# A change to a kernel

A Trainium2 kernel in raw Bass. Each change is traced through the code before it is run; then its result is given, and at the end why.

## The inputs

From the reference program:

~~~python
kernel_name = 'mk_cond_seq_d2_seqx_r4_d72e26'
~~~

The reference program's inputs, by name, type and shape:

~~~text
x: float32 [32, 256, 256]
cond_2048: float32 [32, 512]
mask_BxS_ff1: float32 [32, 256]
mask_BxS_ik0: int32 [32, 256]
L0_cond_norm_w: float32 [256]
L0_cond_norm_b: float32 [256]
L0_cond_q_w: float32 [256, 256]
L0_cond_q_b: float32 [256]
L0_cond_k_w: float32 [256, 256]
L0_cond_k_b: float32 [256]
L0_cond_v_w: float32 [256, 256]
L0_cond_v_b: float32 [256]
L0_cond_emb_w: float32 [512, 512]
L0_cond_emb_b: float32 [512]
L0_cond_sb_norm_w: float32 [256]
L0_cond_sb_norm_b: float32 [256]
L0_cond_out_w: float32 [256, 256]
L0_cond_out_b: float32 [256]
L1_cond_norm_scale: float32 [256]
L1_cond_norm_bias: float32 [256]
L1_cond_Wq: float32 [256, 256]
L1_cond_bq: float32 [256]
L1_cond_Wk: float32 [256, 256]
L1_cond_bk: float32 [256]
L1_cond_Wv: float32 [256, 256]
L1_cond_bv: float32 [256]
L1_cond_film_emb_W: float32 [512, 512]
L1_cond_film_emb_b: float32 [512]
L1_cond_film_norm_scale: float32 [256]
L1_cond_film_norm_bias: float32 [256]
L1_cond_film_out_W: float32 [256, 256]
L1_cond_film_out_b: float32 [256]
~~~

## The kernel

This version passes the check below. Parts that the changes do not touch are left out, as marked.

~~~python
from contextlib import ExitStack
import numpy as np
import concourse.bass as bass
from concourse import mybir
F32 = mybir.dt.float32
F32R = mybir.dt.float32r
I32 = mybir.dt.int32
ALU = mybir.AluOpType
ACT = mybir.ActivationFunctionType
AX = mybir.AxisListType
B = 32
T = 256
D = 256
# ... lines 14 to 21 left out
LOADS = (4, 2, 1, 5)
# ... lines 23 to 34 left out
def kernel_body(nc, x, cond, mask_f, mask_i, weights, emb, cols, rows, ident_d, diag_d, fill, out):
    md = nc.dram_tensor("mask_parts", (B, 2, T), F32, kind="Internal").ap()
    nd = nc.dram_tensor("key_mask", (B, T), F32, kind="Internal").ap()
    yd = nc.dram_tensor("y_normed", (B, 128, 2, D), F32, kind="Internal").ap()
    with ExitStack() as ctx:
        def sb(name, shape, dt=F32, scope=ctx):
            return scope.enter_context(nc.sbuf_tensor("sb_" + name, shape, dt))
        def sem(name):
            return ctx.enter_context(nc.semaphore(name))
        psT = [ctx.enter_context(nc.psum_tensor(f"psT{i}", [128, 1024], F32)) for i in range(2)]
        psMM = ctx.enter_context(nc.psum_tensor("psM", [128, 1024], F32))
        psM = [psMM[:, 512 * i:512 * i + 512] for i in range(2)]
        psY = ctx.enter_context(nc.psum_tensor("psY", [128, 512], F32))
        psX = ctx.enter_context(nc.psum_tensor("psX", [128, 512], F32))
        Woh = [sb(f"Woh{l}", [128, 2, D]) for l in range(2)]
        Wol = [sb(f"Wol{l}", [128, 2, D]) for l in range(2)]
        W0h, W0l = sb("W0h", [128, 3, 2, D]), sb("W0l", [128, 3, 2, D])
        W1h, W1l = sb("W1h", [128, 3, 2, D]), sb("W1l", [128, 3, 2, D])
        with ExitStack() as first:
            heads_of = [[sb(f"{c}s{i}", [128, 8, T], scope=first) for c in "QK"] for i in range(RING)]
# ... lines 55 to 57 left out
        ident = sb("ident", [128, 128])
        xt = [sb(f"xt{i}", [128, 2, D]) for i in range(2)]
        xn = sb("xn", [128, 2, D])
        xT = sb("xT", [128, 2, T])
        xT2 = sb("xT2", [128, 2, T])
        qp = [sb(f"qp{i}", [128, 2, 2, T]) for i in range(2)]
        yT = [sb(f"yT{i}", [128, 4, T]) for i in range(2)]
        yr = sb("yr", [128, 2, D])
        Yn = [sb(f"Yn{i}", [128, 2, D]) for i in range(2)]
        rb = sb("rb", [128, 5, D])
        ob0, qb1, vb1, ob1 = (rb[:, r:r + 1, :].to_broadcast([128, 2, D]) for r in range(1, 5))
        vbx = sb("vbx", [128, D])
# ... lines 70 to 82 left out
        ph = sb("ph", [128, 2])
        bq = sb("bq", [128, 8])
        col = sb("col", [128, 2, 18])
        cT = sb("cT", [128, 4, B])
        FA = sb("FA", [128, 2, 2, B])
        FB = sb("FB", [128, 2, 2, B])
        kT = sb("kT", [128, 2, B])
        mT = sb("mT", [128, 2, B])
        diag = sb("diag", [128, 128])
        BD = sb("BD", [128, 4, 136])
        qm = sb("qm", [128, 2 * H])
        kx = sb("kx", [128, 2])
        ksum = sb("ksum", [128, 2])
        kd2 = sb("kd2", [128, 2])
        kb = sb("kb", [128, 2, 2])
        xTl = [sb(f"xTl{i}", [128, 2, T]) for i in range(2)]
        with ExitStack() as first:
            EW = sb("EW", [128, 2, 4, 2 * D], scope=first)
        with ExitStack() as first:
            P = [sb(f"P{i}", [128, 1024], scope=first) for i in range(4)]
        last = [sb(f"w{i}", [128, 2, T]) for i in range(8)]
        with ExitStack() as first:
            W0 = sb("W0", [128, 3, 2, D], scope=first)
            W1 = sb("W1", [128, 3, 2, D], scope=first)
            Wo = [sb(f"Wo{l}", [128, 2, D], scope=first) for l in range(2)]
            cond_sb = sb("cond", [B, 2 * D], scope=first)
            tc = sb("tc", [128, 4, B], scope=first)
# ... lines 110 to 115 stand in the diff
        own = [sb(f"u{i}", [128, 2, T]) for i in range(13)]
        W = [[w[:, n, :, :] for n in range(3)] + [Wo[l][:, :, :]] for l, w in enumerate((W0, W1))]
        units = [u[:, :, :] for u in own + later + last]
        def unit():
            return units.pop(0)
        y0 = [unit() for _ in range(3)]
        xr = [unit() for _ in range(3)]
        xb = [unit() for _ in range(2)]
        ub, th = ([[unit() for _ in range(2)], None] for _ in range(2))
        hb = [[unit(), None], None]
        x1 = [unit() for _ in range(7)]
        hb[0][1] = unit()
        hh, hl = ([[unit() for _ in range(2)], None] for _ in range(2))
        kr = [unit() for _ in range(2)]
        km, ke, ken = (unit() for _ in range(3))
        tq, vk, kn, qe, yn = ([unit() for _ in range(2)] for _ in range(5))
        ub[1], th[1], hb[1], hh[1], hl[1] = ([unit() for _ in range(2)] for _ in range(5))
        ob = unit()
        R = [psT[0][:, 0:512], psT[0][:, 512:1024], psT[1][:, 0:512], psT[1][:, 512:1024],
             psM[0][:, :], psM[1][:, :], psY[:, :], psX[:, :]]
        r_v, r_q, r_kt, r_f0, r_f1, r_k, r_tr = (
            R[b].rearrange("p (k t) -> p k t", k=2) for b in (0, 2, 3, 4, 5, 6, 7))
        r_qt, r_o0, r_kv, r_o1 = r_q, r_f1, r_k, r_f0
        apart = {("q", 0): R[0], ("k", 0): R[1], ("v", 0): R[2], ("q", 1): R[3], ("v", 1): R[1]}
        def home(what, n):
            return apart.get((what, n), psX[:, :])
        s_ld = [sem(f"s_ld{i}") for i in range(4)]
        s_x = [sem(f"s_x{i}") for i in range(2)]
        s_st, s_rs, s_xn, s_xtr, s_xT, s_xl = (sem(f"s_{n}") for n in ("st", "rs", "xn", "xtr", "xT", "xl"))
        s_w0, s_w1 = sem("s_w0"), sem("s_w1")
        s_lw = [sem(f"s_lw{i}") for i in range(3)]
        s_qm, s_qf, s_hi, s_lo = (sem(f"s_{n}") for n in ("qm", "qf", "hi", "lo"))
        s_in = [[sem(f"s_{c}in{i}") for i in range(RING)] for c in "qk"]
        s_vm, s_v = sem("s_vm"), sem("s_v")
        s_sm, s_mx, s_cx, s_ct, s_cs = (sem(f"s_{n}") for n in ("sm", "mx", "cx", "ct", "cs"))
        s_cin = [sem(f"s_cin{i}") for i in range(2)]
        s_sT, s_ex, s_pv, s_ye, s_yt, s_yd, s_yr, s_y = (
            sem(f"s_{n}") for n in ("sT", "ex", "pv", "ye", "yt", "yd", "yr", "y"))
        s_yo = [sem(f"s_yo{i}") for i in range(2)]
# ... lines 155 to 160 stand in the diff
        e_kr = [sem(f"e_kr{i}") for i in range(2)]
        e_out = sem("e_out")
        (e_f0, e_f1, e_o0, e_o1, e_tr, e_k, e_q, e_v, e_kt, e_qt, e_kv, e_y) = (
            sem(f"e_{n}") for n in ("f0", "f1", "o0", "o1", "tr", "k", "q", "v", "kt", "qt", "kv", "y"))
        (e_u0, e_u1, e_t0, e_t1, e_xn, e_xT, e_ke, e_kn, e_vk, e_qe, e_yn) = (
            sem(f"e_{n}") for n in ("u0", "u1", "t0", "t1", "xn", "xT", "ke", "kn", "vk", "qe", "yn"))
        (e_h0, e_h1, e_x1, e_st0, e_st1, e_xl, e_dq, e_mk, e_mq, e_bd, e_ken, e_yd, e_ob) = (
            sem(f"e_{n}") for n in ("h0", "h1", "x1", "st0", "st1", "xl", "dq", "mk", "mq", "bd", "ken", "yd",
                                    "ob"))
        e_xb, e_xo, e_rs0, e_rs1, e_qs = (sem(f"e_{n}") for n in ("xb", "xo", "rs0", "rs1", "qs"))
        e_hh0, e_hh1, e_hl0, e_hl1, e_kd, e_kb, s_wo = (
            sem(n) for n in ("e_hh0", "e_hh1", "e_hl0", "e_hl1", "e_kd", "e_kb", "s_wo"))
        e_hh, e_hl = (e_hh0, e_hh1), (e_hl0, e_hl1)
        e_f, e_u, e_t, e_h, e_o = (e_f0, e_f1), (e_u0, e_u1), (e_t0, e_t1), (e_h0, e_h1), (e_o0, e_o1)
        e_st, e_rs = (e_st0, e_st1), (e_rs0, e_rs1)
        block = ctx.enter_context(nc.Block())
        def freed(eng, t):
            if 1 <= t <= 4:
                eng.wait_ge(s_sT, 8 * (B - 4 + t))
            if t == 4:
                eng.wait_ge(s_pv, 4 * B)
        @block.sync
        def _(sp):
            def xload(n):
                sp.dma_start(xt[n % 2][:, :, :], x[n].rearrange("(k p) d -> p k d", p=128)).then_inc(s_x[n % 2], 16)
            def filled(i):
                for w, tile in enumerate((Qs[i], Ks[i])):
                    sp.dma_start(tile[3:128:4, :, :], ones[:, w:w + 1, :].to_broadcast([32, 8, T])).then_inc(p_fill, 16)
            xload(0)
            sp.dma_start(ident[:, :], ident_d).then_inc(s_ld[0], 16)
            sp.dma_start(mrow[:, :], mask_f).then_inc(s_ld[0], 16)
            sp.dma_start(irow[:, :], mask_i).then_inc(s_ld[0], 16)
            sp.dma_start(fr[:, :, :], fill).then_inc(s_ld[0], 16)
            sp.dma_start(col[:, :, :], cols).then_inc(s_ld[1], 16)
            for n in range(2):
                sp.dma_start(W0[:, n, :, :], weights[:, 0, n]).then_inc(s_lw[n], 16)
            xload(1)
            sp.dma_start(W0[:, 2, :, :], weights[:, 0, 2]).then_inc(s_lw[2], 16)
            sp.dma_start(rb[:, 0, :], rows[0:1, :].to_broadcast([128, D])).then_inc(s_ld[1], 16)
            sp.dma_start(cond_sb[:, :], cond).then_inc(s_cond, 16)
            sp.wait_ge(p_ve, 4)
            sp.dma_start(md.rearrange("b c t -> b (c t)"), mp[:, :, :]).then_inc(s_md, 16)
            sp.wait_ge(p_act, 1)
            filled(0)
            sp.wait_ge(s_lw[2], 16)
            sp.dma_start(EW[:, :, :, :], emb).then_inc(s_ld[2], 16)
            sp.wait_ge(s_md, 16)
            sp.wait_ge(p_pool, 3)
            def others():
                sp.dma_start(W1[:, :, :, :], weights[:, 1, 0:3]).then_inc(s_ld[3], 16)
                sp.dma_start(diag[:, :], diag_d).then_inc(s_ld[3], 16)
                sp.dma_start(rb[:, 1:5, :], rows[1:5].rearrange("(a r) n -> a r n", a=1).to_broadcast([128, 4, D]))\
                    .then_inc(s_ld[3], 16)
                for l in range(2):
                    sp.dma_start(Wo[l][:, :, :], weights[:, l, 3]).then_inc(s_ld[3], 16)
# ... lines 216 to 233 stand in the diff
            def ystore(n):
                sp.wait_ge(s_y, n + 1)
                sp.dma_start(yd[n], Yn[n % 2][:, :, :]).then_inc(s_yo[n % 2], 16)
            def load(n):
                if n >= 3:
                    sp.wait_ge(e_xb, n - 2)
                sp.dma_start(xr[n % 3], x[n].rearrange("(k p) d -> p k d", p=128)).then_inc(e_xr[n % 3], 16)
            def yload(n):
                sp.wait_ge(s_yo[n % 2], landed(n, 2))
                if n >= 3:
                    sp.wait_ge(e_f0, n - 2)
                sp.dma_start(y0[n % 3], yd[n]).then_inc(e_y0[n % 3], 16)
            def second(t):
                freed(sp, t)
                if ok(t + 2):
                    load(t + 2)
                    yload(t + 2)
                if ok(t - 1):
                    n = t - 1
                    if n >= 2:
                        sp.wait_ge(e_mk, n - 1)
                    sp.dma_start(kr[n % 2][:, 0, :], nd[n:n + 1, :].to_broadcast([128, T])).then_inc(e_kr[n % 2], 16)
                if ok(t - 6):
                    n = t - 6
                    sp.wait_ge(e_ob, n + 1)
                    sp.dma_start(out[n].rearrange("(k p) d -> p k d", p=128), ob).then_inc(e_out, 16)
# ... lines 260 to 290 left out
        def _(g):
# ... lines 292 to 295 left out
            def xnorm(n):
# ... lines 297 to 300 left out
                g.tensor_scalar(ve[:, k], mv[:, k, 1], EPS, None, ALU.add).then_inc(s_rs, 1)
                g.wait_ge(s_rs, 3 * n + 1)
                g.tensor_tensor(rs[:, k], ve[:, k], ph[:, :], ALU.pow).then_inc(s_rs, 1)
                g.tensor_scalar(nm[:, k], mv[:, k, 0], -1.0, 0.0, ALU.mult, ALU.add).then_inc(s_rs, 1)
# ... lines 305 to 309 left out
                for k in range(2):
                    ins = g.tensor_scalar(xn[:, k, :], xt[n % 2][:, k, :], nm[:, k:k + 1], rs[:, k:k + 1],
                                          ALU.add, ALU.mult)
                ins.then_inc(s_xn, 1)
            def ynorm(n):
# ... lines 315 to 318 left out
                g.tensor_scalar(ve[:, k], mv[:, k, 1], EPS, None, ALU.add).then_inc(s_yr, 1)
                g.wait_ge(s_yr, 3 * n + 1)
                g.tensor_tensor(rs[:, k], ve[:, k], ph[:, :], ALU.pow).then_inc(s_yr, 1)
                g.tensor_scalar(nm[:, k], mv[:, k, 0], -1.0, 0.0, ALU.mult, ALU.add).then_inc(s_yr, 1)
# ... lines 323 to 325 left out
                for k in range(2):
                    ins = g.tensor_scalar(Yn[n % 2][:, k, :], yr[:, k, :], nm[:, 2 + k:3 + k], rs[:, 2 + k:3 + k],
                                          ALU.add, ALU.mult)
                ins.then_inc(s_y, 1)
            def split(n, w):
                g.wait_ge(s_qf, 2 * n + w + 1)
                g.tensor_scalar(qp[w][:, 0, :, :].bitcast(F32R), qp[w][:, 1, :, :], 1.0, 0.0, ALU.mult, ALU.add)\
                    .then_inc(s_hi, 1)
                g.wait_ge(s_hi, 2 * n + w + 1)
                g.tensor_tensor(qp[w][:, 1, :, :].bitcast(F32R), qp[w][:, 1, :, :], qp[w][:, 0, :, :], ALU.subtract)\
                    .then_inc(s_lo, 1)
            def csplit(n):
# ... lines 338 to 342 left out
                g.tensor_scalar(hi.bitcast(F32R), c, 1.0, 0.0, ALU.mult, ALU.add).then_inc(s_cx, 1)
# ... lines 344 to 351 left out
            def xb_(n):
                if n == 0:
                    g.wait_ge(s_ld[3], 16 * LOADS[3])
# ... lines 355 to 357 left out
                g.tensor_tensor(xb[n % 2], xr[n % 3], ob0, ALU.add).then_inc(e_xb, 1)
            def rs_(n, l, used):
# ... lines 360 to 363 left out
                g.tensor_scalar(ve[:, k], mv[:, k, 1], EPS, None, ALU.add).then_inc(e_rs[l], 1)
# ... lines 365 to 370 left out
            def xo_(n):
                g.wait_ge(e_xn, n + 1)
                g.tensor_tensor(x1[n % 7], x1[n % 7], ob1, ALU.add).then_inc(e_xo, 1)
            def kb_(n):
# ... lines 375 to 377 left out
                g.tensor_tensor(kb[:, 0, :], kx[:, :], bq[:, 4:6], ALU.add).then_inc(e_kb, 1)
                g.wait_ge(e_kb, 2 * n + 1)
                g.tensor_tensor(kb[:, 1, :], bq[:, 4:6], kb[:, 0, :], ALU.subtract).then_inc(e_kb, 1)
# ... lines 381 to 392 left out
            def qs_(n):
                g.wait_ge(e_mq, n + 1)
                q4 = tq[n % 2].rearrange("p k (h d) -> p (k h) d", d=DH)
                g.tensor_tensor(q4, q4, qm[:, :].rearrange("p (h a) -> p h a", a=1).to_broadcast([128, 2 * H, DH]),
                                ALU.add).then_inc(e_qs, 1)
# ... lines 398 to 433 left out
        def _(a):
            a.wait_ge(s_ld[0], 16 * LOADS[0])
            a.activation(ones[:, :, :].bitcast(F32R), fr[:, :, :], ACT.Identity)
            a.wait_ge(p_pe, 1)
            for k, dst in enumerate((mT, kT)):
                ins = a.activation(dst[:, :, :], psX[:, 2 * B * k:2 * B * k + 2 * B].rearrange("p (k b) -> p k b", k=2),
                                   ACT.Identity)
            ins.then_inc(p_act, 1)
            a.wait_ge(p_act, 1)
            def exps(t, i):
                n, g = stage(t, i, LAG_S)
                if ok(n):
# ... lines 446 to 449 left out
                    a.activation(P[G % 4][:, :], psT[G % 2][:, :], ACT.Exp).then_inc(s_ex, 1)
            def xturned(n):
# ... lines 452 to 454 left out
                a.activation(xT[:, :, :].bitcast(F32R), psX[:, :].rearrange("p (k t) -> p k t", k=2),
                             ACT.Identity).then_inc(s_xT, 1)
            def qk(n, w):
# ... lines 458 to 460 left out
                for o in range(2):
                    ins = a.activation(qp[w][:, 1, o, :], home("qk"[w], n)[:, T * o:T * o + T], ACT.Identity,
                                       bias=bq[:, 2 * w + o:2 * w + o + 1])
                ins.then_inc(s_qf, 1)
            def vmask(n):
# ... lines 466 to 468 left out
                for k in range(2):
                    ins = a.activation(Vp[n % RING][:, k, :, 0:16],
                                       home("v", n)[:, 256 * k:256 * k + 256].rearrange("p (h d) -> p h d", d=DH),
                                       ACT.Identity, scale=mT[:, k, n:n + 1])
                ins.then_inc(s_v, 1)
            def cturned(n):
# ... lines 475 to 477 left out
                a.activation(ct[:, :].bitcast(F32R), psY[0:64, 0:128], ACT.Identity).then_inc(s_cs, 1)
            def yturn(n, gr):
# ... lines 480 to 482 left out
                a.activation(yT[n % 2][:, gr, :], psY[:, 0:T], ACT.Identity).then_inc(s_ye, 1)
            def u_(n, l, src):
                a.wait_ge(e_f[l], n + 1)
                if n == 0:
                    a.wait_ge(p_film, 22)
                if n >= 2:
                    a.wait_ge(e_h[l], n - 1)
                for d in range(2):
                    ins = a.activation(ub[l][n % 2][:, d, :], src[:, d, :], ACT.Identity,
# ... lines 492 to 498 left out
            def xn_(n):
# ... lines 500 to 504 left out
                for i in range(2):
                    ins = a.activation(xn[:, i, :], x1[n % 7][:, i, :], ACT.Identity, bias=nm[:, i:i + 1],
                                       scale=rs[:, i:i + 1])
                ins.then_inc(e_xn, 1)
            def yn_(n):
# ... lines 510 to 512 left out
                for i in range(2):
                    ins = a.activation(yn[n % 2][:, i, :], yr[:, i, :], ACT.Identity, bias=nm[:, 2 + i:3 + i],
                                       scale=rs[:, 2 + i:3 + i])
                ins.then_inc(e_yn, 1)
            def xT_(n):
# ... lines 518 to 522 left out
                a.activation(xT1[n % 2].bitcast(F32R), r_tr, ACT.Identity).then_inc(e_xT, 1)
# ... lines 524 to 531 left out
            def vk_(n):
# ... lines 533 to 535 left out
                for i in range(2):
                    ins = a.activation(vk[n % 2][:, i, :], r_v[:, i, :], ACT.Identity, scale=kT[:, i, n:n + 1])
                ins.then_inc(e_vk, 1)
            def hh_(n, l):
# ... lines 540 to 542 left out
                a.activation(hh[l][n % 2].bitcast(F32R), hb[l][n % 2], ACT.Identity).then_inc(e_hh[l], 1)
# ... lines 544 to 548 left out
            def kn_(n):
# ... lines 550 to 552 left out
                a.activation(kn[n % 2], r_kt, ACT.Identity).then_inc(e_kn, 1)
# ... lines 554 to 564 left out
                    t_(t, 0)
                if ok(t - 4):
                    yn_(t - 4)
                if ok(t):
                    hh_(t, 0)
                if ok(t - 2):
                    vk_(t - 2)
                if ok(t - 1):
                    xn_(t - 1)
                if ok(t - 2):
                    ke_(t - 2)
                if ok(t - 1):
                    xT_(t - 1)
                if ok(t - 5):
                    hh_(t - 5, 1)
                if ok(t - 4):
                    u_(t - 4, 1, r_f1)
            def slot(t, i):
                if (t, i) in ((0, 2), (0, 4)):
                    a.wait_ge(p_pe, 1 + i // 2)
                    a.wait_ge(s_ld[1], 16 * LOADS[1])
                    for c in range(i - 2, i):
                        ins = a.activation(bq[:, c:c + 1], psM[i // 2 - 1][:, c % 2:c % 2 + 1], ACT.Identity,
                                           bias=col[:, 0, 4 + c:5 + c])
                    ins.then_inc(p_act, 1)
                    a.wait_ge(p_act, 1 + i // 2)
                if (t, i) == (1, 4):
# ... lines 592 to 607 stand in the diff
                    yturn(t - 4, 1)
                if i == 1 and ok(t):
                    xturned(t)
                if i == 2 and ok(t - 4):
                    yturn(t - 4, 2)
                if i == 3 and ok(t):
                    qk(t, 0)
                if i == 4 and ok(t - 4):
                    yturn(t - 4, 3)
                if i == 5 and ok(t):
                    qk(t, 1)
                if i == 6 and ok(t - 3):
                    yturn(t - 3, 0)
                if i == 7 and ok(t - 2):
                    cturned(t - 2)
                if i == 7 and ok(t):
                    vmask(t)
                exps(t, i)
            for t in range(TURNS):
                for i in range(8):
                    if (t, i) in EARLY:
                        second(EARLY[t, i])
                    slot(t, i)
            for t in range(len(EARLY), ROUNDS):
                second(t)
        @block.vector
        def _(v):
# ... lines 635 to 644 left out
            v.wait_ge(s_ld[0], 16 * LOADS[0])
            v.tensor_scalar(mr3[:, :], irow[:, :], 1, None, ALU.is_equal).then_inc(p_mneg, 1)
            v.wait_ge(p_mneg, 1)
            v.tensor_scalar(keep[:, :], mr3[:, :], -1.0, 1.0, ALU.mult, ALU.add).then_inc(p_mneg, 1)
            v.wait_ge(p_mneg, 2)
            v.tensor_scalar(mr3[:, :], mr3[:, :], NEG, None, ALU.mult).then_inc(p_mneg, 1)
            v.tensor_scalar(mr2[:, :], mrow[:, :], -1.0, 1.0, ALU.mult, ALU.add).then_inc(p_ve, 1)
            v.wait_ge(p_ve, 1)
            v.tensor_scalar(mr2[:, :], mr2[:, :], -1000000.0, None, ALU.mult).then_inc(p_ve, 1)
            v.wait_ge(p_ve, 2)
            v.tensor_copy(mp[:, 0, :].bitcast(F32R), mr2[:, :]).then_inc(p_ve, 1)
            v.wait_ge(p_ve, 3)
            v.tensor_tensor(mp[:, 1, :].bitcast(F32R), mr2[:, :], mp[:, 0, :], ALU.subtract).then_inc(p_ve, 1)
            def scaled(l, n, part):
                wh, wl, scaled_of = ((W0h, W0l, s_w0), (W1h, W1l, s_w1))[l]
                if part == 0:
                    for k in range(2):
                        ins = v.tensor_scalar(wh[:, n, k, :].bitcast(F32R), W[l][n][:, k, :], col[:, l, k:k + 1], None,
                                              ALU.mult)
                else:
                    v.wait_ge(scaled_of, 2 * n + 1)
                    for k in range(2):
                        ins = v.scalar_tensor_tensor(wl[:, n, k, :].bitcast(F32R), W[l][n][:, k, :], col[:, l, k:k + 1],
                                                     wh[:, n, k, :], ALU.mult, ALU.subtract)
                ins.then_inc(scaled_of, 1)
            def first_weight(n):
                v.wait_ge(s_lw[n], 16)
                scaled(0, n, 0)
                scaled(0, n, 1)
            def out_weight(l, part):
                if part == 0:
                    v.tensor_copy(Woh[l][:, :, :].bitcast(F32R), Wo[l][:, :, :]).then_inc(s_wo, 1)
                else:
                    v.wait_ge(s_wo, 2 * l + 1)
                    v.tensor_tensor(Wol[l][:, :, :].bitcast(F32R), Wo[l][:, :, :], Woh[l][:, :, :], ALU.subtract)\
                        .then_inc(s_wo, 1)
            v.wait_ge(s_ld[1], 16 * LOADS[1])
# ... lines 682 to 688 stand in the diff
                                            ALU.add).then_inc(p_film, 1)
                    v.wait_ge(p_film, 6)
                elif step < 3:
                    l = step - 1
                    for d in range(2):
                        v.tensor_scalar(FA[:, l, d, :], sc[:, l, d, :], col[:, l, 12 + d:13 + d], 0.5, ALU.mult,
                                        ALU.mult).then_inc(p_film, 1)
                        v.scalar_tensor_tensor(FB[:, l, d, :], sc[:, l, d, :], col[:, l, 14 + d:15 + d],
                                               ev[:, l, 2 + d, :], ALU.mult, ALU.add).then_inc(p_film, 1)
                else:
                    v.wait_ge(p_film, 14)
                    for l in range(2):
                        for d in range(2):
                            v.tensor_scalar(FB[:, l, d, :], FB[:, l, d, :], col[:, l, 10 + d:11 + d], 0.5, ALU.add,
                                            ALU.mult).then_inc(p_film, 1)
                    v.wait_ge(s_ld[3], 16 * LOADS[3])
                    for k in range(4):
                        v.tensor_copy(BD[:, k, 128:136], diag[:, 0:128].rearrange("p (h e) -> p h e", e=DH)[:, :, 0])\
                            .then_inc(p_film, 1)
            def reduce(n, j):
                v.wait_ge(s_sm, 8 * n + j + 1)
                if n >= 2 and j == 0:
                    v.wait_ge(s_cx, 2 * n - 2)
                v.tensor_reduce(cm[n % 2][:, 4 * j:4 * j + 4], psMM[:, :].rearrange("p (k t) -> p k t", k=4),
                                AX.X, ALU.max, negate=True).then_inc(s_mx, 1)
            def xlow(n):
# ... lines 715 to 734 left out
            def h_(n, l):
# ... lines 736 to 738 left out
                v.scalar_tensor_tensor(hb[l][n % 2], th[l][n % 2], 1.0, ub[l][n % 2], ALU.add, ALU.mult)\
                    .then_inc(e_h[l], 1)
            def x1_(n):
# ... lines 742 to 745 left out
                v.tensor_tensor(x1[n % 7], r_o0, xb[n % 2], ALU.add).then_inc(e_x1, 1)
# ... lines 747 to 771 left out
            def dk_(n):
# ... lines 773 to 776 left out
                for i in range(2):
                    ins = v.tensor_tensor_reduce(km[:, i, :], r_k[:, i, :], kr[n % 2][:, 0, :], 1.0, 2.0 * NEG, ALU.add,
# ... lines 779 to 785 left out
            def bd_(n):
# ... lines 787 to 789 left out
                for f in range(2):
                    ins = v.scalar_tensor_tensor(BD[:, 2 * (n % 2) + f, 0:128], r_kv[:, f, 0:128], bq[:, 6 + f:7 + f],
                                                 diag[:, :], ALU.add, ALU.mult)
                ins.then_inc(e_bd, 1)
            def yd_(n):
# ... lines 795 to 799 left out
                ps = psT[0][:, :].rearrange("p (c w) -> p c w", c=4)
# ... lines 801 to 811 left out
            def ob_(n):
# ... lines 813 to 816 left out
                v.tensor_tensor(ob, r_o1, x1[n % 7], ALU.add).then_inc(e_ob, 1)
            def dq_(n):
# ... lines 819 to 821 left out
                v.tensor_tensor(tq[n % 2], r_q, qb1, ALU.add).then_inc(e_dq, 1)
            def mq_(n):
# ... lines 824 to 826 left out
                v.tensor_reduce(qm[:, :], tq[n % 2].rearrange("p k (h d) -> p (k h) d", d=DH), AX.X, ALU.max,
# ... lines 828 to 835 left out
                if ok(t - 5):
                    h_(t - 5, 1)
                if ok(t):
                    h_(t, 0)
                if ok(t - 2):
                    dk_(t - 2)
                    dq_(t - 2)
                    mq_(t - 2)
                if ok(t - 3):
                    bd_(t - 3)
                if ok(t):
                    hl_(t)
                if ok(t - 2):
                    kd_(t - 2)
                if ok(t - 6):
                    ob_(t - 6)
                if ok(t - 1):
                    xl_(t - 1)
                if ok(t - 3):
                    yd_(t - 3)
            def slot(t, i):
                if (t, i) == (0, 2):
                    v.wait_ge(p_pe, 4)
                    v.tensor_tensor(rb[:, 0, :], rb[:, 0, :], psY[:, 0:256], ALU.add).then_inc(p_vb, 1)
                    v.wait_ge(p_vb, 1)
                    v.tensor_copy(vbx[:, :].bitcast(F32R), rb[:, 0, :]).then_inc(p_vb, 1)
                    v.wait_ge(p_vb, 2)
# ... lines 863 to 878 stand in the diff
                    scaled(1, t - 6, i // 4)
                if t in (9, 10) and i in (1, 5):
                    out_weight(t - 9, i // 4)
                n, j = stage(t, i, LAG_M)
                if ok(n):
                    reduce(n, j)
                if i == 0 and ok(t - 5):
                    divide(t - 5, 1)
# ... lines 887 to 895 stand in the diff
                        ins = v.tensor_scalar(xn[:, k, :], xt[1][:, k, :], mv[:, k, 0:1], rs[:, k:k + 1],
                                              ALU.subtract, ALU.mult)
                    ins.then_inc(s_xn, 1)
                    first_weight(2)
                if i == 2 and ok(t - 5):
                    ystats(t - 5, 1)
                if i in (3, 5) and t >= 1 and ok(t + 1):
                    stats(t + 1, i // 2 - 1)
                if i == 4 and ok(t - 4):
                    divide(t - 4, 0)
                if i == 6 and ok(t - 4):
                    ystats(t - 4, 0)
            for t in range(TURNS):
                for i in range(8):
                    if (t, i) in EARLY:
                        second(EARLY[t, i])
                    slot(t, i)
            for t in range(len(EARLY), ROUNDS):
                second(t)
        @block.tensor
        def _(pe):
            def product(dst, lhs, rhs, o=None, r=None, last=True):
                def part(a, d, k):
                    return (a[:, d, :] if k is None else a[:, d, 128 * k:128 * k + 128]).bitcast(F32R)
                terms = [(a, b, d) for a, b in ((0, 1), (1, 0), (0, 0)) for d in range(2)]
                for m, (a, b, d) in enumerate(terms):
                    ins = pe.matmul(dst, part(lhs[a], d, o), part(rhs[b], d, r), start=(m == 0), stop=(last and m == 5))
                return ins
            def natural(dst, l, n):
                for i in range(2):
                    ins = product(dst[:, i, :], (hh[l][n % 2], hl[l][n % 2]), (Woh[l], Wol[l]), o=i)
                return ins
            def turned(dst, src):
                for a in range(2):
                    for b in range(2):
                        ins = pe.transpose(dst[:, a, 128 * b:128 * b + 128], src[b][:, 128 * a:128 * a + 128],
                                           ident[:, :])
                return ins
            def column(dst, l, w):
                for o in range(2):
                    for k in range(2):
                        ins = pe.matmul(dst[:, o:o + 1], W[l][w][:, k, 128 * o:128 * o + 128],
                                        col[:, l, 2 + k:3 + k], start=(k == 0), stop=(k == 1))
                return ins
            def row(dst, l, w):
                for k in range(2):
# ... lines 942 to 951 stand in the diff
            for n, src in enumerate((mrow, keep)):
                for k in range(2):
                    c = 2 * B * n + B * k
                    ins = pe.transpose(psX[:, c:c + B], src[:, 128 * k:128 * k + 128], ident[0:B, 0:B])
            ins.then_inc(p_pe, 1)
            pe.wait_ge(p_act, 1)
            def scores(n, g):
                G = 8 * n + g
                if g == 0:
                    pe.wait_ge(s_cin[n % 2], landed(n, 2))
                if G >= 2:
                    pe.wait_ge(s_ex, G - 1)
                for m in range(2):
                    for o in range(2):
                        p, c = 64 * o, 512 * o + 256 * m
                        ins = pe.matmul(psT[G % 2][:, c:c + 256],
                                        Ks[n % RING][p:p + 64, g, 128 * m:128 * m + 128].bitcast(F32R),
                                        Qs[n % RING][p:p + 64, g, :].bitcast(F32R), start=True, stop=True)
                ins.then_inc(s_sT, 1)
            def rowmax(n, j):
                if j == 0:
                    pe.wait_ge(s_in[0][n % RING], landed(n, RING, 4))
                    pe.wait_ge(s_in[1][n % RING], landed(n, RING, 5))
                if 8 * n + j >= 1:
                    pe.wait_ge(s_mx, 8 * n + j)
                for k in range(2):
                    for o in range(2):
                        p = 64 * o
                        ins = pe.matmul(psM[o][:, 256 * k:256 * k + 256],
# ... lines 981 to 983 left out
            def values(n, gr):
                pe.wait_ge(s_ex, 8 * n + 2 * gr + 2)
                if gr == 0:
                    pe.wait_ge(s_v, n + 1)
# ... lines 988 to 1002 left out
            def cturn(n):
# ... lines 1004 to 1006 left out
                pe.transpose(psY[0:64, 0:128], cx[:, :, :, :].rearrange("p o c k -> p (o c k)"), ident[:, :])\
                    .then_inc(s_ct, 1)
            def yturn(n, k):
# ... lines 1010 to 1015 left out
                for q in range(4):
                    ins = pe.transpose(psY[:, 128 * q:128 * q + 128], yT[n % 2][:, q, 128 * k:128 * k + 128],
                                       ident[:, :])
                ins.then_inc(s_yt, 1)
            def xturn(n):
# ... lines 1021 to 1023 left out
                elif n >= 3:
                    pe.wait_ge(s_v, n)
                for d in range(2):
                    for k in range(2):
                        ins = pe.transpose(psX[:, 256 * d + 128 * k:256 * d + 128 * k + 128],
                                           xn[:, k, 128 * d:128 * d + 128], ident[:, :])
# ... lines 1030 to 1038 left out
            def vals(n):
                if n >= 1:
                    pe.wait_ge(s_qf, 2 * n + 2)
                for k in range(2):
                    dst = home("v", n)[:, 256 * k:256 * k + 256]
                    product(dst, (xT, xT2), (W0h[:, 2, :, :], W0l[:, 2, :, :]), o=k, last=False)
                    if n == 0 and k == 0:
                        pe.wait_ge(p_vb, 3)
                    ins = pe.matmul(dst, c64[:, :].bitcast(F32R), vbx[:, :].bitcast(F32R), start=False, stop=True)
# ... lines 1048 to 1136 left out
            def tr_(n):
                if n == 0:
                    pe.wait_ge(s_v, B)
# ... lines 1140 to 1149 left out
                pe.wait_ge(e_qs, n + 1)
                pe.wait_ge(e_dq, n + 1)
                turned(r_qt, [tq[n % 2][:, i, :] for i in range(2)]).then_inc(e_qt, 1)
            def second(t):
                freed(pe, t)
                if ok(t):
                    f0_(t)
                if ok(t - 3):
                    kt_(t - 3)
                if ok(t - 1):
                    o0_(t - 1)
                if ok(t - 2):
                    k_(t - 2)
                    v_(t - 2)
                    q_(t - 2)
                if ok(t - 3):
                    kv_(t - 3)
                if ok(t - 6):
                    o1_(t - 6)
                if ok(t - 1):
                    tr_(t - 1)
                if ok(t - 3):
                    y_(t - 3)
                if ok(t - 4):
                    f1_(t - 4)
                if ok(t - 2):
                    qt_(t - 2)
# ... lines 1177 to 1186 stand in the diff
                    pe.wait_ge(s_w0, i)
                if (t, i) == (0, 6):
                    pe.wait_ge(p_pool, 2)
                if (t, i) == (1, 3):
                    pe.wait_ge(s_cond, 16)
                    pe.wait_ge(p_act, 3)
                    for k in range(4):
# ... lines 1194 to 1205 stand in the diff
                if ok(n) and i in AFTER_LONG:
                    rowmax(n, j)
                m, g = stage(t, i, LAG_S)
                if ok(m):
# ... lines 1210 to 1229 stand in the diff
                    yturn(t - 5, 1)
                if i == 1 and ok(t - 4):
                    values(t - 4, 2)
                if i == 2 and ok(t):
                    qk(t, 0)
                if i == 3 and ok(t - 4):
                    values(t - 4, 3)
                if i == 4 and ok(t - 4):
                    yturn(t - 4, 0)
                if i == 4 and ok(t):
                    qk(t, 1)
                if i == 5 and ok(t - 3):
                    values(t - 3, 0)
                if i == 6 and ok(t - 2):
                    cturn(t - 2)
                if i == 6 and ok(t):
                    vals(t)
                if i == 7 and ok(t - 3):
                    values(t - 3, 1)
            for t in range(TURNS):
                for i in range(8):
                    if (t, i) in EARLY:
                        second(EARLY[t, i])
                    slot(t, i)
            for t in range(len(EARLY), ROUNDS):
                second(t)
# ... lines 1256 to 1260 left out
def packed(inputs):
    w = [by_d(layer(inputs, 0, "q_w k_w")) + layer(inputs, 0, "v_w out_w"), layer(inputs, 1, "Wq Wk Wv film_out_W")]
    w = np.stack([np.stack([np.asarray(a).reshape(2, 128, D) for a in ws]) for ws in w])
    e = np.stack([np.asarray(layer(inputs, 0, "emb_w")[0]), np.asarray(layer(inputs, 1, "film_emb_W")[0])])
    c = [layer(inputs, 0, "norm_w norm_b") + by_d(layer(inputs, 0, "q_b k_b"))
         + layer(inputs, 0, "emb_b sb_norm_w sb_norm_b v_b"),
         layer(inputs, 1, "norm_scale norm_bias bq bk film_emb_b film_norm_scale film_norm_bias bv")]
# ... lines 1268 to 1270 left out
    r = np.stack([np.asarray(a) for a in layer(inputs, 0, "v_b out_b") + layer(inputs, 1, "bq bv film_out_b")])
    return {
        "weights": np.ascontiguousarray(w.transpose(3, 0, 1, 2, 4)),
        "emb": np.ascontiguousarray(e.reshape(2, 4, 128, 2 * D).transpose(2, 0, 1, 3)),
        "cols": np.ascontiguousarray(c.transpose(2, 0, 1)),
        "rows": r,
        "ident": np.eye(128, dtype=np.float32),
# ... lines 1278 to 1280 left out
def kernel(**inputs):
# ... lines 1282 to 1293 left out
    args.append(nc.dram_tensor("out_0", (B, T, D), F32, kind="ExternalOutput").ap())
# ... lines 1295 to 1297 left out
~~~

## The check

Each version is built for the chip and then run in the instruction-level simulator with its race detector on. The run must end, and the outputs must be finite and agree with the reference within bounds. A version can fail by a data race, a semaphore race, a deadlock, NaN or inf, wrong values, a read of memory that it has not written, or a refusal by the build. The simulator fills memory that was never written with NaN and refuses most reads of bytes that still belong to an earlier tile. The race detector takes semaphore waits and drains, with what follows from them, as order. Queue order serves between TensorE's matmuls and transposes, except in the row-tile case below; on another engine it does not order a compute instruction's write after an earlier compute instruction's read, whatever the distance. It also counts as data races, when nothing orders them, two engines on one PSUM bank and 32-partition quadrant, reads included; two matmuls from different row tiles of one tiling mode into one bank and quadrant; and two Pool instructions in which different Q7 cores both read or both write the same 16 partitions, the cores being counted from each operand's start partition. A wait on an engine's compute instruction covers its earlier compute instructions. Most reads of SBUF or PSUM bytes last written under another tensor's name are refused, padding included.

## Change 1, to the kernel above

~~~diff
--- before.py
+++ after.py
@@ -110,6 +110,8 @@
             fr, ones = (sb(n, [32, 2, T], scope=first) for n in ("fr", "ones"))
             sc = sb("sc", [128, 2, 2, B], scope=first)
             ev = sb("ev", [128, 2, 4, B], scope=first)
+            es = sb("es", [128, 2, 2 * D], scope=first)
+            sum4 = sb("sum4", [128, B], scope=first)
             mrow, mr2, mr3, keep = (sb(f"m{i}", [B, T], scope=first) for i in range(4))
             irow = sb("irow", [B, T], I32, scope=first)
             mp = sb("mp", [B, 2, T], scope=first)
@@ -155,6 +157,7 @@
         p_ve, p_pe, p_act, p_pool, p_mneg, p_film = (
             sem(f"p_{n}") for n in ("ve", "pe", "act", "pool", "mneg", "film"))
         p_fill, p_vb, s_cond = sem("p_fill"), sem("p_vb"), sem("s_cond")
+        p_sum = sem("p_sum")
         s_md = sem("s_md")
         e_y0 = [sem(f"e_y0{i}") for i in range(3)]
         e_xr = [sem(f"e_xr{i}") for i in range(3)]
@@ -216,18 +219,20 @@
                 sp.wait_ge(p_mneg, 3)
                 sp.dma_start(nd, mr3[:, :]).then_inc(s_md, 16)
             def parts(n, w):
-                sp.wait_ge(s_lo, 2 * n + w + 1)
                 if n >= RING:
                     sp.wait_ge(s_sT, 8 * (n - RING) + 8)
                 dst, b = (Qs, Ks)[w][n % RING], s_in[w][n % RING]
-                for r, part in enumerate(((0, 1, 0), (0, 0, 1))[w]):
-                    sp.dma_start(dst[r:128:4, :, :], qp[w][:, part, :, :]).then_inc(b, 16)
                 if w:
                     for o in range(2):
                         sp.dma_start(dst[64 * o + 7:64 * o + 64:32, :, :],
                                      md[n].rearrange("c (a t) -> c a t", a=1).to_broadcast([2, 8, T])).then_inc(b, 16)
                 else:
                     sp.dma_start(dst[SHIFTS, :, :], zero[:, :]).then_inc(b, 16)
+                sp.wait_ge(s_hi, 2 * n + w + 1)
+                for r in ((0, 2), (0, 1))[w]:
+                    sp.dma_start(dst[r:128:4, :, :], qp[w][:, 0, :, :]).then_inc(b, 16)
+                sp.wait_ge(s_lo, 2 * n + w + 1)
+                sp.dma_start(dst[1 + w:128:4, :, :], qp[w][:, 1, :, :]).then_inc(b, 16)
             def c_in(n):
                 sp.wait_ge(s_cs, n + 1)
                 sp.dma_start(Qs[n % RING][SHIFTS, :, :], ct[:, :]).then_inc(s_cin[n % 2], 16)
@@ -592,16 +597,18 @@
                     a.wait_ge(p_pe, 5)
                     a.activation(tc[:, :, :], psM[1][:, 0:4 * B].rearrange("p (k b) -> p k b", k=4), ACT.Tanh,
                                  scale=0.5).then_inc(p_act, 1)
-                if (t, i) == (2, 5):
-                    a.wait_ge(p_pe, 6)
-                    a.activation(ev[:, :, :, :], psT[0][:, 0:8 * B].rearrange("p (l o b) -> p l o b", l=2, o=4),
-                                 ACT.Identity).then_inc(p_act, 1)
-                if (t, i) == (2, 7):
-                    a.wait_ge(p_pe, 7)
+                if (t, i) in ((1, 7), (2, 1)):
+                    l = 1 - i // 7
+                    a.wait_ge(p_pe, 6 + l)
+                    a.activation(es[:, l, :], psT[0][:, 512 * l:512 * l + 512], ACT.Identity).then_inc(p_act, 1)
+                if (t, i) == (2, 6):
+                    a.wait_ge(p_pe, 8)
+                    a.activation(ev[:, :, :, :], psT[1][:, 0:8 * B].rearrange("p (l o b) -> p l o b", l=2, o=4),
+                                 ACT.Identity)
                     for o in range(2):
-                        a.activation(bq[:, 4 + o:5 + o], psT[0][:, 512 + o:513 + o], ACT.Identity,
+                        a.activation(bq[:, 4 + o:5 + o], psT[1][:, 512 + o:513 + o], ACT.Identity,
                                      bias=col[:, 1, 6 + o:7 + o])
-                        ins = a.activation(bq[:, 6 + o:7 + o], psT[0][:, 514 + o:515 + o], ACT.Identity,
+                        ins = a.activation(bq[:, 6 + o:7 + o], psT[1][:, 514 + o:515 + o], ACT.Identity,
                                            bias=col[:, 1, 16 + o:17 + o])
                     ins.then_inc(p_act, 1)
                 if i == 0 and ok(t - 4):
@@ -682,7 +689,7 @@
             first_weight(0)
             def film(step):
                 if step == 0:
-                    v.wait_ge(p_act, 6)
+                    v.wait_ge(p_act, 7)
                     for l in range(2):
                         for d in range(2):
                             v.tensor_scalar(sc[:, l, d, :], ev[:, l, d, :], col[:, l, 8 + d:9 + d], 1.0, ALU.add,
@@ -863,16 +870,17 @@
                     v.tensor_tensor(vbx[64:128, :].bitcast(F32R), rb[64:128, 0, :], vbx[64:128, :], ALU.subtract)\
                         .then_inc(p_vb, 1)
                 if (t, i) == (1, 4):
+                    v.tensor_reduce(sum4[:, :], ident[:, :].rearrange("p (j b) -> p b j", j=4), AX.X, ALU.add)\
+                        .then_inc(p_sum, 1)
                     v.wait_ge(p_act, 4)
                     v.scalar_tensor_tensor(cT[:, :, :], tc[:, :, :], 1.0,
                                            psM[1][:, 0:4 * B].rearrange("p (k b) -> p k b", k=4),
                                            ALU.add, ALU.mult).then_inc(p_film, 1)
                     v.wait_ge(p_film, 1)
                     v.tensor_scalar(cT[:, :, :], cT[:, :, :], 0.5, None, ALU.mult).then_inc(p_film, 1)
-                if (t, i) == (2, 7):
-                    v.wait_ge(p_pe, 7)
-                    v.tensor_tensor(rb[:, 2, :], rb[:, 2, :], psT[1][:, 0:256], ALU.add)
-                    v.tensor_tensor(rb[:, 3, :], rb[:, 3, :], psT[1][:, 512:768], ALU.add).then_inc(p_ve, 1)
+                if (t, i) == (3, 0):
+                    v.wait_ge(p_pe, 9)
+                    v.tensor_tensor(rb[:, 2, :], rb[:, 2, :], psT[0][:, 0:256], ALU.add).then_inc(p_ve, 1)
                 if t == 5 and i % 2 == 1:
                     film(i // 2)
                 if t in (6, 7, 8) and i in (1, 5):
@@ -887,9 +895,9 @@
                 if i == 1 and ok(t):
                     xlow(t)
                 if (t, i) == (0, 1):
+                    first_weight(1)
                     stats(1, 0)
                     stats(1, 1)
-                    first_weight(1)
                     v.wait_ge(s_rs, 6)
                     v.wait_ge(s_xtr, 1)
                     for k in range(2):
@@ -942,10 +950,16 @@
                     ins = pe.matmul(dst, col[:, l, 2 + k:3 + k].to_broadcast([128, 128]), W[l][w][:, k, :],
                                     start=(k == 0), stop=(k == 1))
                 return ins
-            def embed(c):
+            def embed(l):
                 for k in range(4):
-                    ins = pe.matmul(psT[0][:, B * c:B * c + B], EW[:, c // 4, k, 128 * (c % 4):128 * (c % 4) + 128],
-                                    cT[:, k, :], start=(k == 0), stop=(k == 3))
+                    ins = pe.matmul(psT[0][32 * k:32 * k + 32, 512 * l:512 * l + 512], cT[:, k, :], EW[:, l, k, :],
+                                    start=True, stop=True)
+                return ins
+            def gather(l):
+                for o in range(4):
+                    c = 4 * B * l + B * o
+                    ins = pe.matmul(psT[1][:, c:c + B], es[:, l, 128 * o:128 * o + 128], sum4[:, :], start=True,
+                                    stop=True)
                 return ins
             pe.wait_ge(s_ld[0], 16 * LOADS[0])
             pe.wait_ge(p_mneg, 2)
@@ -1177,10 +1191,12 @@
             def slot(t, i):
                 if (t, i) == (0, 1):
                     pe.wait_ge(s_ld[1], 16 * LOADS[1])
-                if t == 0 and i in (1, 3):
-                    pe.wait_ge(s_lw[i // 2], 16)
-                    column(psM[i // 2][:, 0:2], 0, i // 2).then_inc(p_pe, 1)
-                if (t, i) == (0, 3):
+                if (t, i) == (0, 1):
+                    pe.wait_ge(s_lw[0], 16)
+                    column(psM[0][:, 0:2], 0, 0).then_inc(p_pe, 1)
+                if (t, i) == (0, 5):
+                    pe.wait_ge(s_lw[1], 16)
+                    column(psM[1][:, 0:2], 0, 1).then_inc(p_pe, 1)
                     pe.wait_ge(s_lw[2], 16)
                     row(psY[:, 0:256], 0, 2).then_inc(p_pe, 1)
                 if t == 0 and i in (2, 4, 6):
@@ -1194,12 +1210,8 @@
                         ins = pe.transpose(psM[1][:, B * k:B * k + B], cond_sb[:, 128 * k:128 * k + 128],
                                            ident[0:B, 0:B])
                     ins.then_inc(p_pe, 1)
-                if (t, i) == (1, 5):
-                    pe.wait_ge(p_act, 4)
-                    pe.wait_ge(p_film, 2)
-                    pe.wait_ge(s_ld[2], 16 * LOADS[2])
                 if (t, i) == (3, 2):
-                    pe.wait_ge(p_act, 6)
+                    pe.wait_ge(p_act, 7)
                     pe.wait_ge(p_ve, 5)
                     pe.wait_ge(p_pool, 4)
                 n, j = stage(t, i, LAG_M)
@@ -1210,20 +1222,25 @@
                     scores(m, g)
                 if ok(n) and i not in AFTER_LONG:
                     rowmax(n, j)
-                if 13 <= 8 * t + i < 21:
-                    ins = embed(8 * t + i - 13)
-                    if (t, i) == (2, 4):
-                        ins.then_inc(p_pe, 1)
+                if (t, i) == (1, 7):
+                    pe.wait_ge(p_film, 2)
+                    pe.wait_ge(s_ld[2], 16 * LOADS[2])
+                    embed(0).then_inc(p_pe, 1)
                 if (t, i) == (2, 1):
+                    pe.wait_ge(s_v, 2)
+                    embed(1).then_inc(p_pe, 1)
+                if (t, i) == (2, 3):
                     pe.wait_ge(s_ld[3], 16 * LOADS[3])
-                    pe.wait_ge(s_v, 2)
-                    column(psT[0][:, 512:514], 1, 1)
-                if (t, i) == (2, 3):
-                    column(psT[0][:, 514:516], 1, 2)
+                    pe.wait_ge(p_act, 5)
+                    pe.wait_ge(p_sum, 1)
+                    gather(0)
+                    column(psT[1][:, 512:514], 1, 1)
                 if (t, i) == (2, 5):
-                    row(psT[1][:, 0:256], 1, 0)
-                if (t, i) == (2, 6):
-                    row(psT[1][:, 512:768], 1, 2).then_inc(p_pe, 1)
+                    pe.wait_ge(p_act, 6)
+                    gather(1)
+                    column(psT[1][:, 514:516], 1, 2).then_inc(p_pe, 1)
+                if (t, i) == (2, 7):
+                    row(psT[0][:, 0:256], 1, 0).then_inc(p_pe, 1)
                 if i == 0 and ok(t):
                     xturn(t)
                 if i == 0 and ok(t - 5):
~~~

### Trace

1. The hunks in diff order:
 - New SBUF `es` [128,2,512] and `sum4` [128,32]; new semaphore `p_sum`.
 - `parts`: the mask and zero DMAs come first, then hi parts after `s_hi`, then the lo part after `s_lo`.
 - ACT: `es` copies at (1,7) and (2,1) from the psT[0] banks; `ev` and `bq[4:8]` move to (2,6), from psT[1].
 - DVE `film(0)` waits `p_act` 7; `sum4` is made at (1,4); rb row 2 is added at (3,0) from psT[0]; the rb row 3 add is gone; `first_weight(1)` moves ahead of `stats(1,*)`.
 - PE: `embed(l)` by column tiles, `gather(l)`; column psM[1] and row psY move from (0,3) to (0,5).
 - The (1,5) block of three waits is removed; (3,2) waits `p_act` 7; embed, gather, column and row get new slots, with `p_film` 2 and `s_ld[2]` now waited inside (1,7).

2. `parts` counts. w=0: zero 1, hi rows 0 and 2, lo row 1, so 4 DMAs, matching `landed(n, RING, 4)`. w=1: mask 2, hi rows 0 and 1, lo row 2, so 5, matching 5. Row placement equals the old tuples (0,1,0) and (0,0,1). Hi is read after `s_hi` >= 2n+w+1, and the following Pool subtract only reads hi. For n>=RING the `s_sT` wait still precedes every write. The order of `filled` against the early zero and mask DMAs rests on left-out SP lines; nothing can be claimed there.

3. `p_pe` values: 1 masks, 2 at (0,1), 3 and 4 at (0,5), 5 cond at (1,3), 6 `embed(0)`, 7 `embed(1)`, 8 at (2,5), 9 at (2,7). `p_act`: 1, 2 and 3 (bq), 4 (tc), 5 and 6 (es), 7 (ev, bq). `l = 1 - i // 7` gives 0 at i=7 and 1 at i=1, with waits 6 and 7. `p_ve` still reaches 5. The numbers agree.

4. Does moving the columns to (0,5) deadlock? DVE at (0,2) waits `p_pe` 4, so it stands until PE reaches (0,5). PE at (0,4) needs `s_w0` >= 4, given by `first_weight(1)` in DVE (0,1), ahead of the block. ACT at (0,4) waits 3, and no printed PE line up to (0,5) needs ACT's (0,4). vbx is needed only at (0,6). No cycle shows.

5. `embed(l)`: lhsT `cT[:, k, :]` is 128x32, rhs 128x512, output partitions 32k to 32k+31, one 2 KiB bank. The Trainium skill's PSUM page puts the zero region at bank x written quadrant, so four `start=True` matmuls in four quadrants do not disturb one another. All use the full row range, so no row tiles differ.

6. `gather`: `sum4[p,b]` sums ident[p, 32j+b] over j, so it is 1 where p mod 32 = b. Then es.T @ sum4 sums the four K chunks, giving [128,32] per (l,o) at column 128l+32o, as `ev` reads. `p_sum` 1 covers sum4; `p_act` 5 and 6 cover es.

7. psT reuse. `embed(0)` overwrites R[0], read by `qk(0,0)`; vals(1) waited `s_qf` 4. `embed(1)` overwrites R[1], read by `vmask(1)`; `s_v` 2 covers it. `gather(0)` overwrites R[2] and the column R[3]; `s_v` 2 covers both. The row at (2,7) overwrites `embed(0)` output after `p_act` 6. `scores(0,0)` follows `p_act` 7 and `p_ve` 5. These close.

8. rb row 3 loses its norm bias term. The printed value path uses `bq[:, 6 + f]` in `bd_`, and no printed line reads `vb1`. No finding from the printed code.

9. The removed (1,5) block held `p_act` 4, `p_film` 2 and `s_ld[2]`, ahead of `rowmax`. What besides embed did they guard? At (1,3) PE transposes cond into `psM[1][:, 0:128]`. ACT's tanh at (1,4) reads it (`p_act` 4), then DVE's `scalar_tensor_tensor` reads `psM[1][:, 0:4 * B]` (`p_film` 1). `rowmax` writes `psM[o][:, 256 * k:...]` for o=0 and 1, so it writes those very bytes of psM[1].

10. When is the first rowmax? LAG_M is left out, but it can be bounded. PE `cturn(n)` is at 8n+22 and turns `cx`, made from all eight maxima of n; `reduce(n,7)` follows `rowmax(n,7)` at 8n+LAG_M+7. A rowmax after slot 8n+22 would put PE behind its own later instruction, so LAG_M <= 15. The lower side: before slot 13 the old code would write psM[1] with no wait on those reads, so its passing points to 13 or more. The first rowmax is therefore at (1,5), (1,6) or (1,7).

11. In each case is it ordered after DVE's read? In (1,7) both rowmax calls stand above `pe.wait_ge(p_film, 2)`, so the new wait is too late even for LAG_M = 15. `rowmax(0,0)` waits only `s_in[0][0]` and `s_in[1][0]`; `8 * n + j >= 1` is false, so no `s_mx`. The `s_in` increments come from SP DMAs behind `s_hi` and `s_lo` 1 and 2, Pool results of ACT's `qk(0,*)` at (0,3) and (0,5), all earlier than (1,4). `qk(1,1)` lies between, with part of its waits left out; its inputs xT and xT2 come from slot (1,1) work.

12. Could `vals(1)` at (1,6) supply it? It waits `s_qf` 4, raised by ACT at (1,5), after the tanh. That orders ACT only for a rowmax at (1,7), and orders nothing of DVE. DVE's read waits `p_act` 4, then signals only `p_film`, which PE meets later. So a PE write and a DVE read of one psM[1] bank and quadrant have no printed order. The PSUM page treats TensorE write with VectorE read on one bank x quadrant as a collision.

13. Remaining places: `film(0)` with `p_act` 7 closes; rb row 2 at (3,0) has `p_pe` 9. `es` adds 4 KiB in the scoped area; the SBUF total cannot be formed from the printed lines.

14. The counts, new operands and new PSUM homes hold. The one fault left is that the removed waits also kept `rowmax(0,0)` off psM[1] while the cond transpose is still being read by DVE, and by ACT if the slot is 13 or 14. An unseen wait could close it, but every printed path leaves it open. The forecast is a data race on psM[1].

Verdict before the run: it fails with a data race (chance of passing: 17 in 100).

### Result

The version failed with a data race.

~~~text
PsumBankConflict: PSUM bank conflict (core 0): Activation READ(psM) and the earlier PE WRITE(psM) both use PSUM bank 5, partitions 0-31, and nothing orders them: the earlier instruction is PE instruction #92 and engine Activation is only synchronized with PE instructions through #76.
Prior Instruction I-10102 :  PE Matmult out=[dt.float32@psM_set+768:[[1024, 128], [1, 256]]] in=[dt.float32r@sb_Ks0_set+131072:[[2048, 64], [1, 256]], dt.float32r@sb_Qs0_set+131200:[[2048, 64], [1, 128]]] start_tensor_calc=True stop_tensor_calc=True tile_size=(64, 128) tile_position=(64, 0)  update:S[s_sm]++1
Current Instruction I-3314 : ACT Activation wait:S[p_pe]>=5 out=[dt.float32@sb_tc_set:[[128, 128], [1, 128]]] in=[dt.float32@psM_set+512:[[1024, 128], [1, 128]], 0, 0.5, 0] func=ActivationFunctionType.Tanh  update:S[p_act]++1
~~~

## Trying a fix

Steps 9 to 11 found it: the message's Matmult, writing `psM_set+768`, has `rowmax`'s k=1, o=1 output in `psM[1]`, bank 5; the Tanh reading +512 is the cond read, waiting `p_pe` 5. PE needs `p_film` 1 before any `rowmax`, since DVE's later read implies ACT's.

~~~diff
--- before.py
+++ after.py
@@ -1211,4 +1211,6 @@
                                            ident[0:B, 0:B])
                     ins.then_inc(p_pe, 1)
+                if (t, i) == (1, 5):
+                    pe.wait_ge(p_film, 1)
                 if (t, i) == (3, 2):
                     pe.wait_ge(p_act, 7)
~~~

PE at (1,5) now waits for DVE's read of `psM[1]`, which itself waited for ACT's tanh through `p_act` 4, so both reads precede every `rowmax`. The cond transposes are raised at (1,3), so no cycle shows, and the `embed` waits stay at (1,7). The remaining risk is a fault hidden so far: the early mask and zero DMAs in `parts` against `filled` for later ring slots, or the left-out reuse of the scoped memory. Chance of passing: 77 in 100.

The patched version passed the check.

The run confirms that `p_film` 1 at (1,5) orders the read the message named; the patched version was not run on a chip. It cures the fault: both readers of `psM[1]` now precede any `rowmax`. DVE's read was not tested alone. It gives up PE running past (1,5) before DVE's read, earlier than needed if the left-out `LAG_M` is 14. The failing message rules out 15: `vals(1)` at (1,6) waits `s_qf` 4, which would have ordered ACT's Tanh before a rowmax at (1,7). The `embed` waits stay at (1,7); no other printed place needs mending.

## Why change 1 failed

The rule that decides the case is bank x quadrant: a TensorE write and a ScalarE or VectorE read there need an order, even on disjoint columns. It comes from the check and from the Trainium skill's PSUM page, by which such a pair, when the two overlap in time, raises `PSUM_COLLISION` and the reads mostly return wrong data. Before the change, `p_act` 4 and `p_film` 2 at (1,5) gave that order.

The k=0 matmul can also overwrite the condition before it is read. A chip is exposed whenever the two overlap or the matmul runs first.

The trace in hindsight. The forecast was right. Steps 9 to 12 decided it. Step 10's window of slots 13 to 15 rests on the left-out `LAG_M` and on the old version passing; step 11 leaves part of `qk(1,1)`'s waits unseen. The failing run settles that no unseen wait orders this rowmax with ACT's Tanh. The DVE read that steps 12 and 14 put first is likely exposed too, but the message names only ACT. The pass settles for the checker the doubts in step 2 on the early zero and mask DMAs, in step 8 on the dropped rb row 3 add, and in step 13 on space; the patched version keeps all three changes.

To carry over. When a block of waits is moved along with the matmuls it seems to serve, list every later write on that engine that it also held back, and check each reused PSUM bank and quadrant against the pending ScalarE and VectorE reads and writes there, disjoint columns included.
